# A change to a kernel

A Trainium2 kernel in raw Bass. Each change is traced through the code before it is run; then its result is given, and at the end why.

## The inputs

From the reference program:

~~~python
kernel_name = 'mk_flamingo_gated_d1_seqx_r2_3d3e7c'
~~~

The reference program's inputs, by name, type and shape:

~~~text
x: float32 [8, 224, 1024]
ctx_2048: float32 [8, 750, 1024]
g_xattn: float32 [1]
g_ffn: float32 [1]
L0_xattn_Wq: float32 [1024, 1024]
L0_xattn_Wk: float32 [1024, 1024]
L0_xattn_Wv: float32 [1024, 1024]
L0_ffn_w1: float32 [2816, 1024]
L0_ffn_w2: float32 [2816, 1024]
L0_ffn_w3: float32 [1024, 2816]
~~~

## The kernel

This version passes the check below. Parts that the changes do not touch are left out, as marked.

~~~python
from contextlib import ExitStack
import concourse.bass as bass
from concourse import mybir
ALU = mybir.AluOpType
ACT = mybir.ActivationFunctionType
AX_X = mybir.AxisListType.X
F32 = mybir.dt.float32
F32R = mybir.dt.float32r
F16 = mybir.dt.float16
BF16 = mybir.dt.bfloat16
P = 128
B, S, D = 8, 224, 1024
SK = 750
NH, DH = 32, 32
F = 2816
KC = D // P
TOK = B * S
NT = TOK // P
KT, KW = 6, 125
G, HG = 4, 8
GC = HG * DH
# ... lines 22 to 28 stand in the diff
NL = TOK // LT
FJ = F // P
CH = ((0, 512), (512, 512), (1024, 512), (1536, 256))
MP = 2 * P
NM = TOK // MP
WPAIRS = 3 * FJ // 2
LN_EPS, RMS_EPS, Q_EPS = 1e-5, 1e-6, 1e-8
SCALE = float(DH) ** -0.5
ROOT = float(DH) ** 0.5
LN128 = 4.852030263919617
def wait(eng, sem, n):
    if not isinstance(n, int) or n > 0:
        eng.wait_ge(sem, n)
def flamingo_kernel(nc, x_d, ctx_d, wq_d, wkv_d, wffn_d, gates_d, out_d):
    qst_d = nc.dram_tensor("q_stacks", [G, P, HG, TOK], F16, kind="Internal").ap()
    att_d = nc.dram_tensor("attention", [U, S, GC], F32, kind="Internal").ap()
    x1_d = nc.dram_tensor("x_after_attention", [TOK, D], F32, kind="Internal").ap()
    hid_d = nc.dram_tensor("hidden", [P, FJ, 2, TOK], F16, kind="Internal").ap()
    top = ExitStack()
    def sem(name):
        return top.enter_context(nc.semaphore(name))
    def sb(scope, name, shape, dt):
        return scope.enter_context(nc.sbuf_tensor(name, shape, dt))
    with top:
        ident = sb(top, "ident", [P, P], F32)
        identh = sb(top, "identh", [P, P], F16)
        ones = sb(top, "ones", [P, P], F32)
        mhalf = sb(top, "mhalf", [P, 16], F32)
        mone = sb(top, "mone", [P, HG], F32)
        lneps = sb(top, "lneps", [P, 1], F32)
# ... lines 59 to 65 stand in the diff
        def bank(b, dt=F32):
            v = ps[:, b, :]
            return v if dt == F32 else v.bitcast(dt)
        ab = ExitStack()
# ... lines 70 to 80 left out
        qsq = sb(pa, "qsq", [P, 16, DH], F32)
        qhat = sb(pa, "qhat", [P, 16, DH], F32)
        qnat = sb(pa, "qnat", [P, 2, 16, 4, DH], F16)
        qTs = sb(pa, "qTs", [P, 2, 16, P], F16)
# ... lines 85 to 96 left out
        kst = sb(pb, "kst", [P, 2, HG, SK], F16)
        val = sb(pb, "val", [P, 2, KT, HG, VW], BF16)
        qT = sb(pb, "qT", [P, 2, HG, S], F16)
        pf = sb(pb, "pf", [P, 6, 2 * S], F32)
        phi = sb(pb, "phi", [P, 6, 2, S], F16)
        plo = sb(pb, "plo", [P, 6, 2, S], F16)
        ksq = sb(pb, "ksq", [P, HG, DH], F32)
        khat = sb(pb, "khat", [P, HG, DH], F32)
        knat = sb(pb, "knat", [P, 2, HG, 4, DH], F16)
        vres = sb(pb, "vres", [P, HG, DH], F32)
# ... lines 107 to 113 left out
        gbuf = sb(pb, "gbuf", [P, 2, 2, D], F32)
# ... lines 115 to 157 left out
        gw_in = [sem(f"gw_in{i}") for i in range(2)]
        chi_ready = sem("chi_ready"); clo_ready = sem("clo_ready"); kv_ready = sem("kv_ready")
        ksq_ready = sem("ksq_ready"); kss_ready = sem("kss_ready"); kms_ready = sem("kms_ready")
        krs_ready = sem("krs_ready"); khat_ready = sem("khat_ready"); khi_ready = sem("khi_ready")
        klo_ready = sem("klo_ready"); kT_ready = sem("kT_ready"); kst_ready = sem("kst_ready")
        v1_ready = sem("v1_ready"); vres_ready = sem("vres_ready"); v2_ready = sem("v2_ready")
        v3_ready = sem("v3_ready")
        s_ready = sem("s_ready"); p_ready = sem("p_ready"); phi_ready = sem("phi_ready")
        plo_ready = sem("plo_ready"); pv_done = sem("pv_done"); o_ready = sem("o_ready")
        pool_step = sem("pool_step"); att_ready = sem("att_ready")
        att_saved = [sem(f"att_saved{i}") for i in range(2)]
        gsum_ready = sem("gsum_ready"); gmat_ready = sem("gmat_ready")
# ... lines 170 to 193 left out
        def units(eng, unit, group=None):
# ... lines 195 to 207 left out
            unit(U, 0, U, None, None)
            unit(U + 1, 1, U + 1, None, None)
        def projects(k):
            return k < U
        def attends(k, r, lag):
            return (k >= 2 or (k == 1 and r >= lag)) and k <= U or (k == U + 1 and r < lag)
        def behind(k, t, n):
            if k == 0:
                return t >= n
            return k < U or (k == U and t < n)
        def phase_a_over(eng):
            eng.wait_ge(qTa_ready, 2 * NT)
            eng.wait_ge(qTb_ready, 2 * NT)
            for c in range(2):
                eng.wait_ge(q_saved[c], 32 * NT)
        def phase_b_over(eng):
            for s in range(2):
                eng.wait_ge(att_saved[s], 32 * (U // 2))
            eng.wait_ge(gall_ready, 1)
        block = top.enter_context(nc.Block())
        @block.sync
        def _(sp):
# ... lines 230 to 237 left out
            def save_q(h, i, c):
                sp.wait_ge(qTa_ready, h + 1)
                sp.wait_ge(qTb_ready, h + 1)
                for g in range(2):
                    sp.dma_start(qst_d[2 * c + g, :, :, bass.ds(i * P, P)],
                                 qTs[:, c, HG * g:HG * g + HG, :]).then_inc(q_saved[c], 16)
            def step_a(i, par, last):
                if not last:
# ... lines 246 to 256 stand in the diff
                sp.dma_start(craw[:, slot, :, :], ctx_d[idx, :, :, :]).then_inc(ctx_in[slot], 16)
            def save_att(a, par):
                sp.wait_ge(att_ready, 2 * a + 2)
                for qt, n in enumerate(QROWS):
                    sp.dma_start(att_d[a, qt * P:qt * P + n, :],
                                 oatt[0:n, par, qt, :, :].rearrange("p h d -> p (h d)")
                                 ).then_inc(att_saved[par], 16)
            def unit_b(u, par, k, b, g):
                if projects(k):
                    for t in range(KT):
                        load_ctx(u * KT + t, (par * KT + t) % 3, b * KT + t)
                        if t == 0:
                            if k >= 2:
                                sp.wait_ge(s_ready, (u - 1) * NQ)
                            sp.dma_start(qT[:, par, :, :],
# ... lines 272 to 282 stand in the diff
            def prefetch_w(g):
                sp.wait_ge(wklo_ready, KC * g)
                sp.dma_start(wkraw[:, :, :], wkv_d[g, :, :, :]).then_inc(wk_in, 16)
# ... lines 286 to 302 left out
            unit_b(U, 0, U, None, None)
            unit_b(U + 1, 1, U + 1, None, None)
            phase_b_over(sp)
            def load_l(i, s, b):
                sp.dma_start(cx[:, s, :], x_d.rearrange("i p d -> (i p) d")[bass.ds(i * LT, LT), :]
                             ).then_inc(lx_in[s], 16)
                for g in range(G):
                    sp.dma_start(ca[:, s, GC * g:GC * g + GC],
                                 att_d[g * B + b, LT * s:LT * s + LT, :]).then_inc(lx_in[s], 16)
            def save_x1(i, s):
                sp.wait_ge(x1_ready, i + 1)
                sp.dma_start(x1_d[bass.ds(i * LT, LT), :], ca[:, s, :]).then_inc(x1_saved[s], 16)
# ... lines 315 to 343 left out
            def load_hid(m, par):
                sp.dma_start(hid[:, par, :, :, :], hid_d[:, :, :, bass.ds(m * MP, MP)]).then_inc(hid_in[par], 16)
            def load_x1(m, tt):
                sp.dma_start(x1b[:, tt, :], x1_d[bass.ds(m * MP + tt * P, P), :]).then_inc(x1_in[tt], 16)
            def save_out(m, tt):
                sp.wait_ge(ob_ready, m * 2 + tt + 1)
                sp.dma_start(out_d[bass.ds(m * MP + tt * P, P), :], ob[:, tt, :]).then_inc(out_saved[tt], 16)
# ... lines 351 to 371 left out
        def _(pool):
            pool.memset(ident[:, :], 0.0).then_inc(pool_step, 1)
            pool.memset(identh[:, :], 0.0).then_inc(pool_step, 1)
# ... lines 375 to 378 left out
            pool.memset(rmseps[:, :], DH * RMS_EPS).then_inc(consts_ready, 1)
# ... lines 380 to 384 left out
            def x_rstd(i, par):
                pool.wait_ge(mv_ready, i + 1)
                wait(pool, xrs_ready, i)
                pool.tensor_tensor(vep[:, :], bag[:, par, 1:2], lneps[:, :], ALU.add).then_inc(vep_ready, 1)
                pool.wait_ge(vep_ready, i + 1)
                wait(pool, xn_ready, i - 1)
                pool.tensor_tensor(xrs[:, par, :], vep[:, :], mhalf[:, 0:1], ALU.pow).then_inc(xrs_ready, 1)
            def q_rstd(h):
                pool.wait_ge(qss_ready, h + 1)
                wait(pool, qrs_ready, h)
                pool.tensor_tensor(qms[:, :], qss[:, :], rmseps[:, :], ALU.add).then_inc(qms_ready, 1)
                pool.wait_ge(qms_ready, h + 1)
                wait(pool, qhat_ready, h)
# ... lines 398 to 400 left out
            def step_a(i, par, last):
                q_rstd(2 * i)
                q_rstd(2 * i + 1)
                if not last:
# ... lines 405 to 407 left out
            def k_rstd(T):
                pool.wait_ge(kss_ready, T + 1)
                wait(pool, krs_ready, T)
                pool.tensor_tensor(kms[0:KW, :], kss[0:KW, :], rmseps[0:KW, 0:HG], ALU.add
                                   ).then_inc(kms_ready, 1)
                pool.wait_ge(kms_ready, T + 1)
                wait(pool, khat_ready, T)
                pool.tensor_tensor(krs[0:KW, :], kms[0:KW, :], mhalf[0:KW, 0:HG], ALU.pow
                                   ).then_inc(krs_ready, 1)
            o_step = sem("o_step")
            def attend_out(a, par, qt):
                n = QROWS[qt]
                o = oraw[0:n, par, qt, :, :]
                done = a * 6 + 3 * qt
                if qt == 0:
                    pool.wait_ge(o_ready, a * 8 + 8)
                    wait(pool, att_saved[par], (a - par) * 16)
                wait(pool, att_ready, a * 2 + qt)
                pool.tensor_tensor(osum[0:n, :, :], o[:, :, 0:DH], o[:, :, 2 * DH:3 * DH], ALU.add
                                   ).then_inc(o_step, 1)
                pool.wait_ge(o_step, done + 1)
                pool.tensor_tensor(osum[0:n, :, :], osum[0:n, :, :], o[:, :, DH:2 * DH], ALU.add
                                   ).then_inc(o_step, 1)
                pool.tensor_tensor(oinv[0:n, :], o[:, :, 3 * DH], mone[0:n, :], ALU.pow).then_inc(o_step, 1)
                pool.wait_ge(o_step, done + 3)
                pool.tensor_tensor(oatt[0:n, par, qt, :, :], osum[0:n, :, :],
                                   oinv[0:n, :].unsqueeze(2).to_broadcast([n, HG, DH]), ALU.mult
                                   ).then_inc(att_ready, 1)
            def unit_b(u, par, k, b, g):
# ... lines 437 to 444 stand in the diff
                pool.wait_ge(lmv_ready, i + 1)
                wait(pool, lrs_ready, i)
                pool.tensor_tensor(cve[:, :], cag[:, s, 1:2], lneps[0:LT, :], ALU.add).then_inc(lve_ready, 1)
                pool.wait_ge(lve_ready, i + 1)
                wait(pool, cn_ready, i - 1)
# ... lines 450 to 456 left out
        def _(act):
            act.wait_ge(gates_in, 16)
            act.activation(tanhs[:, :], gates[:, :], ACT.Tanh).then_inc(tanh_ready, 1)
            def x_high(i, par):
                act.wait_ge(xT_ready, i + 1)
                wait(act, q_ready, 2 * (i - 1))
                act.activation(xhi[:, par, :], ps[:, 0:2, :].rearrange("p b n -> p (b n)"), ACT.Copy
                               ).then_inc(xhi_ready, 1)
            x_high(0, 0)
            for kc in range(KC):
                act.wait_ge(wq_in[kc % 4], 16 * (kc // 4 + 1))
                act.activation(wqhi[:, kc, :], wqraw[:, kc % 4, :], ACT.Copy).then_inc(wqhi_ready, 1)
            def w_high(g):
                act.wait_ge(wk_in, g * 16 + 16)
                if not isinstance(g, int):
# ... lines 472 to 478 stand in the diff
                act.activation(qsq[:, :, :], bank(b).rearrange("p (h d) -> p h d", d=DH), ACT.Square
                               ).then_inc(qsq_ready, 1)
            def half_high(h, c):
                act.wait_ge(qhat_ready, h + 1)
                wait(act, qT_ready, h - 1)
                act.activation(qnat[:, c, :, 0:4:2, :],
                               qhat[:, :, :].unsqueeze(2).to_broadcast([P, 16, 2, DH]), ACT.Copy
                               ).then_inc(qhi_ready, 1)
            def half_out(h, i, c):
                act.wait_ge(qT_ready, h + 1)
                if not isinstance(i, int) or i > 0:
                    act.wait_ge(q_saved[c], i * 32)
                act.activation(qTs[:, c, 0:8, :], bank(4 + 2 * c, F16).rearrange("p (h n) -> p h n", n=P),
# ... lines 492 to 508 stand in the diff
                act.wait_ge(ctx_in[slot], use)
                wait(act, kv_ready, T - 1)
                act.activation(chi[:, par, :, :], craw[:, slot, :, :], ACT.Copy).then_inc(chi_ready, 1)
            ctx_high(0, 0, 0, 16)
            def group_b(g):
                if not isinstance(g, int):
                    w_high(g)
            def unit_b(u, par, k, b, g):
                for r in range(NQ):
# ... lines 518 to 553 stand in the diff
                            wait(act, att_ready, (u - 2) * 2)
                        for qt, n in enumerate(QROWS):
                            c0 = 2 * VW * qt
# ... lines 557 to 576 stand in the diff
                act.wait_ge(cn_ready, i + 1)
                if not isinstance(i, int):
                    act.wait_ge(cnT_ready, i - 1)
                act.activation(cnh[:, s, :], cn[:, s, :], ACT.Copy).then_inc(cnh_ready, 1)
            def l_out(i, s):
                act.wait_ge(cnT_ready, i + 1)
                act.activation(xnTh[:, :, bass.ds(i * LT, LT)],
                               bank(4 + 2 * s, F16).rearrange("p (k n) -> p k n", n=P)[:, :, 0:LT], ACT.Copy
# ... lines 585 to 593 left out
            def hidden(j, first):
                for c, (c0, n) in enumerate(CH):
                    m = j * 4 + c
                    act.wait_ge(h_ready, m + 1)
                    wait(act, hf_ready, m - 1)
                    act.activation(sg[:, c % 2, 0:n], bank(c % 2)[:, 0:n], ACT.Sigmoid).then_inc(sg_ready, 1)
                    act.wait_ge(hf_ready, m + 1)
                    if not (first and c < 2):
                        act.wait_ge(hid_saved[c % 2], j * 32 + 16 * (c // 2))
                    act.activation(hh[:, c % 2, 0, 0:n], hf[:, c % 2, 0:n], ACT.Copy).then_inc(hh_ready, 1)
# ... lines 604 to 607 left out
        def _(dve):
            def x_norm(i, par):
                dve.wait_ge(x_in[par], (i - par) * 8 + 16)
                wait(dve, mv_ready, i)
                wait(dve, xn_ready, i - 1)
                for c in range(2):
                    dve.bn_stats(bst[:, c, :], xraw[:, par, 512 * c:512 * c + 512])
                dve.drain()
                dve.bn_aggr(bag[:, par, :], bst[:, :, :]).then_inc(mv_ready, 1)
            def x_norm2(i, par):
                dve.wait_ge(xrs_ready, i + 1)
                wait(dve, xT_ready, i)
                dve.tensor_scalar(xn[:, :], xraw[:, par, :], bag[:, par, 0:1], xrs[:, par, :], ALU.subtract,
                                  ALU.mult).then_inc(xn_ready, 1)
            def x_low(i, par):
                dve.wait_ge(xhi_ready, i + 1)
                dve.tensor_tensor(xlo[:, par, :], ps[:, 0:2, :].rearrange("p b n -> p (b n)"),
                                  xhi[:, par, :].bitcast(F32), ALU.subtract).then_inc(xlo_ready, 1)
            x_norm(0, 0)
            x_norm(1, 1)
            x_norm2(0, 0)
            x_low(0, 0)
            for kc in range(KC):
                dve.wait_ge(wqhi_ready, kc + 1)
# ... lines 632 to 641 stand in the diff
                                         scalar=ROOT, in1=qrs[:, :].unsqueeze(2).to_broadcast([P, 16, DH]),
                                         op0=ALU.mult, op1=ALU.mult).then_inc(qhat_ready, 1)
            def half_low(h, c):
                dve.wait_ge(qhi_ready, h + 1)
                dve.tensor_tensor(qnat[:, c, :, 1:4:2, :],
                                  qhat[:, :, :].unsqueeze(2).to_broadcast([P, 16, 2, DH]),
                                  qnat[:, c, :, 0:4:2, :], ALU.subtract).then_inc(qlo_ready, 1)
            def half_out(h, i, c):
                dve.wait_ge(qT_ready, h + 1)
                if not isinstance(i, int) or i > 0:
                    dve.wait_ge(q_saved[c], i * 32)
                dve.tensor_copy(qTs[:, c, 8:16, :], bank(5 + 2 * c, F16).rearrange("p (h n) -> p h n", n=P)
# ... lines 654 to 674 stand in the diff
                    dve.tensor_tensor(wklo[:, kc, :], wkraw[:, kc, :], wkhi[:, kc, :].bitcast(F32),
                                      ALU.subtract).then_inc(wklo_ready, 1)
            w_low(0)
            phase_a_over(dve)
            dve.memset(val[:, :, :, :, 3 * DH:VW], 1.0).then_inc(v3_ready, 1)
            def ctx_low(T, par, slot):
                dve.wait_ge(chi_ready, T + 1)
                dve.tensor_tensor(clo[:, par, :, :], craw[:, slot, :, :], chi[:, par, :, :].bitcast(F32),
                                  ALU.subtract).then_inc(clo_ready, 1)
# ... lines 684 to 687 left out
            def unit_b(u, par, k, b, g):
                for r in range(NQ):
                    t, j = r // 4, r % 4
                    Tb = u * KT + (t - 1)
# ... lines 692 to 712 stand in the diff
                        wait(dve, s_ready, (u - 1) * NQ if t >= 2 else (u - 2) * NQ)
# ... lines 714 to 749 stand in the diff
            dve.tensor_scalar(thr[:, 0, :], bank(0)[:, 0:3], 1.0 / (F * D), Q_EPS, ALU.mult, ALU.add
                              ).then_inc(thr_step, 1)
            dve.wait_ge(thr_step, 1)
# ... lines 753 to 757 left out
            def l_sum(i, s):
                dve.wait_ge(lx_in[s], (i - s) * 40 + 80)
                dve.scalar_tensor_tensor(out=ca[:, s, :], in0=ca[:, s, :], scalar=tanhs[0:LT, 0:1],
                                         in1=cx[:, s, :], op0=ALU.mult, op1=ALU.add).then_inc(x1_ready, 1)
                dve.wait_ge(x1_ready, i + 1)
                wait(dve, lmv_ready, i)
                wait(dve, cn_ready, i - 1)
# ... lines 765 to 768 left out
            def l_norm(i, s):
# ... lines 770 to 772 left out
                dve.tensor_scalar(cn[:, s, :], ca[:, s, :], cag[:, s, 0:1], crs[:, s, :], ALU.subtract,
                                  ALU.mult).then_inc(cn_ready, 1)
            def l_low(i, s):
# ... lines 776 to 778 left out
                dve.tensor_tensor(cnl[:, s, :], cn[:, s, :], cnh[:, s, :], ALU.subtract).then_inc(cnl_ready, 1)
            def l_out(i, s):
                dve.wait_ge(cnT_ready, i + 1)
                dve.tensor_copy(xnTl[:, :, bass.ds(i * LT, LT)],
                                bank(5 + 2 * s, F16).rearrange("p (k n) -> p k n", n=P)[:, :, 0:LT]
# ... lines 784 to 796 left out
            def quantise(j, pair, s):
                dve.wait_ge(w_in[s], pair * 48 + 48)
                for m in range(3):
                    n = j * 3 + m
                    wait(dve, wquant_ready, n)
# ... lines 802 to 804 left out
                    if m < 2:
                        if m == 0:
                            wait(dve, h_ready, (j - 1) * 4)
# ... lines 808 to 813 left out
            def hidden(j, first):
                for c, (c0, n) in enumerate(CH):
# ... lines 816 to 822 left out
                    dve.tensor_tensor(hh[:, c % 2, 1, 0:n], hf[:, c % 2, 0:n], hh[:, c % 2, 0, 0:n],
                                      ALU.subtract).then_inc(hl_ready, 1)
# ... lines 825 to 833 left out
            def result(m, par, first):
                for tt in range(2):
# ... lines 836 to 840 left out
                    dve.scalar_tensor_tensor(out=ob[:, tt, :], in0=ps[:, b0:b0 + 2, :].rearrange("p b n -> p (b n)"),
                                             scalar=tanhs[:, 1:2], in1=x1b[:, tt, :], op0=ALU.mult,
                                             op1=ALU.add).then_inc(ob_ready, 1)
# ... lines 844 to 848 left out
        def _(pe):
            pe.wait_ge(consts_ready, 7)
            def x_transpose(i):
                pe.wait_ge(xn_ready, i + 1)
                wait(pe, xlo_ready, i)
                for kc in range(KC):
                    mm = pe.transpose(ps[:, kc // 4, (kc % 4) * P:(kc % 4) * P + P],
                                      xn[:, kc * P:kc * P + P], ident[:, :])
                mm.then_inc(xT_ready, 1)
            def q_half(h, i, par, c, first):
                pe.wait_ge(xlo_ready, i + 1)
                wait(pe, qhat_ready, h - 1)
                for kc in range(KC):
                    if first:
                        pe.wait_ge(wqlo_ready, kc + 1)
                    cols = slice(512 * c, 512 * c + 512)
                    for n, (a, w) in enumerate(((xhi, wqhi), (xhi, wqlo), (xlo, wqhi))):
                        mm = pe.matmul(bank(2 + c), a[:, par, kc * P:kc * P + P], w[:, kc, cols],
                                       start=(kc == 0 and n == 0), stop=(kc == KC - 1 and n == 2))
                mm.then_inc(q_ready, 1)
            def q_stack(h, c):
                pe.wait_ge(qlo_ready, h + 1)
                wait(pe, qTa_ready, h - 1)
                wait(pe, qTb_ready, h - 1)
                for n in range(16):
                    b = 4 + 2 * c + n // 8
                    mm = pe.transpose(bank(b, F16)[:, (n % 8) * P:(n % 8) * P + P],
                                      qnat[:, c, n, :, :].rearrange("p a d -> p (a d)"), identh[:, :])
                mm.then_inc(qT_ready, 1)
# ... lines 878 to 892 stand in the diff
                for r in range(NQ):
                    t, j = r // 4, r % 4
                    T = u * KT + t
                    pt = (par * KT + t) % 2
                    if projects(k):
                        if j == 0:
                            pe.wait_ge(clo_ready, T + 1)
                            if k >= 1 or t >= 2:
                                wait(pe, khat_ready, T - 1)
                                wait(pe, vres_ready, T - 1)
                        for kc in (2 * j, 2 * j + 1):
                            if t == 0 and par == 0 and (k == 0 or not isinstance(g, int)):
                                pe.wait_ge(wklo_ready, g * KC + (kc + 1))
                            for n, (a, w) in enumerate(((chi, wkhi), (chi, wklo), (clo, wkhi))):
                                mm = pe.matmul(bank(pt)[0:KW, :], a[:, pt, kc, :], w[:, kc, :],
# ... lines 908 to 922 stand in the diff
                        hd, c = (e % NQ) // 3, e % 3
                        R = (u - 1) * NQ + e
                        if e in (0, 1, 2):
                            pe.wait_ge(kst_ready, (u - 1) * KT + 2 * c + 2)
                        if e == 0:
                            pe.wait_ge(q_in[ap], (u - 1 - ap) * 8 + 16)
                        if not (k == 1 and e < 3):
                            pe.wait_ge(p_ready, R - 2)
                        for n in range(2):
                            kt = 2 * c + n
                            mm = pe.matmul(bank(3 + e % 3)[0:KW, S * n:S * n + S],
                                           kst[:, ap, hd, KW * kt:KW * kt + KW], qT[:, ap, hd, :],
                                           start=True, stop=True)
                        mm.then_inc(s_ready, 1)
                    if attends(k, r, SHIFT + LAG):
                        e = r - SHIFT - LAG
                        ap = 1 - par if e >= 0 else par
                        hd, c = (e % NQ) // 3, e % 3
                        R = (u - 1) * NQ + e
                        sl = e % 6
                        pair = hd // 2
                        if e == 0:
                            pe.wait_ge(v3_ready, u * KT + 1)
                        if e % 6 == 0 and not (k == 1 and e < 12):
                            pe.wait_ge(o_ready, (u - 1) * 8 + 2 * (e // 6) - 2)
                        pe.wait_ge(plo_ready, R + 1)
                        for qt, nq in enumerate(QROWS):
                            c0 = 2 * VW * qt + VW * (hd % 2)
                            o = bank(6 + pair % 2)
                            for n in range(2):
                                kt = 2 * c + n
                                q = slice(P * qt, P * qt + nq)
                                mm = pe.matmul(o[0:nq, c0:c0 + VW], phi[0:KW, sl, n, q], val[0:KW, ap, kt, hd, :],
                                               start=(e % 6 == 0 and qt == 0 and n == 0), stop=False,
                                               skip_group_check=True)
                                mm = pe.matmul(o[0:nq, c0 + DH:c0 + VW], plo[0:KW, sl, n, q],
# ... lines 959 to 964 stand in the diff
            phase_b_over(pe)
            def l_transpose(i, s):
                pe.wait_ge(cnl_ready, i + 1)
# ... lines 968 to 970 left out
                for part, src in enumerate((cnh, cnl)):
                    for kc in range(KC):
                        mm = pe.transpose(bank(4 + 2 * s + part, F16)[:, kc * P:kc * P + LT],
                                          src[:, s, kc * P:kc * P + P], identh[0:LT, 0:LT])
                mm.then_inc(cnT_ready, 1)
# ... lines 976 to 980 left out
            def hidden(j, s, first):
                if first:
                    pe.wait_ge(thr_step, 3)
                pe.wait_ge(wquant_ready, j * 3 + 2)
                for c, (c0, n) in enumerate(CH):
                    if first:
                        pe.wait_ge(xnTh_ready, -(-(c0 + n) // LT))
                        pe.wait_ge(xnTl_ready, -(-(c0 + n) // LT))
                    if not (first and c < 2):
                        pe.wait_ge(hf_ready, j * 4 + c - 1)
                    for m in range(2):
                        o = bank(2 * m + c % 2)[:, 0:n]
                        for kc in range(KC):
                            for part, xt in enumerate((xnTh, xnTl)):
                                mm = pe.matmul(o, w12q[:, s, m, kc, :], xt[:, kc, c0:c0 + n],
                                               start=(kc == 0 and part == 0), stop=(kc == KC - 1 and part == 1))
                    mm.then_inc(h_ready, 1)
# ... lines 998 to 1004 left out
            def result(m, par, first):
                pe.wait_ge(hid_in[par], (m - par) * 8 + 16)
                for tt in range(2):
                    if not first:
                        pe.wait_ge(ob_ready, m * 2 + tt - 3)
                    for c in range(2):
                        for j in range(FJ):
                            for part in range(2):
                                mm = pe.matmul(bank(4 * par + 2 * tt + c),
# ... lines 1014 to 1016 left out
                    mm.then_inc(y_ready, 1)
# ... lines 1018 to 1049 left out
~~~

## The check

Each version is built for the chip and then run in the instruction-level simulator with its race detector on. The run must end, and the outputs must be finite and agree with the reference within bounds. A version can fail by a data race, a semaphore race, a deadlock, NaN or inf, wrong values, a read of memory that it has not written, or a refusal by the build. The simulator fills memory that was never written with NaN and refuses most reads of bytes that still belong to an earlier tile. The race detector takes semaphore waits and drains, with what follows from them, as order. Queue order serves between TensorE's matmuls and transposes, except in the row-tile case below; on another engine it does not order a compute instruction's write after an earlier compute instruction's read, whatever the distance. It also counts as data races, when nothing orders them, two engines on one PSUM bank and 32-partition quadrant, reads included; two matmuls from different row tiles of one tiling mode into one bank and quadrant; and two Pool instructions in which different Q7 cores both read or both write the same 16 partitions, the cores being counted from each operand's start partition. A wait on an engine's compute instruction covers its earlier compute instructions. Most reads of SBUF or PSUM bytes last written under another tensor's name are refused, padding included.

## Change 1, to the kernel above

~~~diff
--- before.py
+++ after.py
@@ -22,7 +22,7 @@
 U = G * B
 NQ = 4 * KT
 VW = 3 * DH + 1
-SHIFT = 4
+SHIFT = 5
 LAG = 3
 QROWS = (P, S - P)
 LT = 112
@@ -59,7 +59,7 @@
         rmseps = sb(top, "rmseps", [P, 16], F32)
         gates = sb(top, "gates", [P, 2], F32)
         tanhs = sb(top, "tanhs", [P, 2], F32)
-        gsum = sb(top, "gsum", [P, WPAIRS], F32)
+        gsum = sb(top, "gsum", [P, 2 * WPAIRS], F32)
         gmat = sb(top, "gmat", [P, 3], F32)
         thr = sb(top, "thr", [P, 3, 3], F32)
         ps = top.enter_context(nc.psum_tensor("ps", [P, 8, 512], F32))
@@ -246,11 +246,11 @@
                     sp.wait_ge(xn_ready, i + 1)
                     sp.dma_start(xraw[:, par, :], x_d[i + 2, :, :]).then_inc(x_in[par], 16)
                 if not (isinstance(i, int) and i == 0):
+                    save_q(2 * i - 2, i - 1, 0)
                     save_q(2 * i - 1, i - 1, 1)
-                save_q(2 * i, i, 0)
             tiles_of_x(sp, step_a)
-            save_q(2 * NT - 1, NT - 1, 1)
             for c in range(2):
+                save_q(2 * NT - 2 + c, NT - 1, c)
                 sp.wait_ge(q_saved[c], 32 * NT)
             def load_ctx(T, slot, idx):
                 wait(sp, clo_ready, T - 2)
@@ -272,11 +272,11 @@
                                          qst_d[g, :, :, bass.ds(b * S, S)]).then_inc(q_in[par], 16)
                         if t == 1:
                             if k >= 2:
-                                sp.wait_ge(gsum_ready, u - 1)
+                                sp.wait_ge(gsum_ready, u * 2 - 2)
                             sp.dma_start(gbuf[:, par, :, :], wffn_d[u, :, :, :]).then_inc(gw_in[par], 16)
                 if k == U:
                     load_ctx(U * KT, 0, 0)
-                    sp.wait_ge(gsum_ready, U - 1)
+                    sp.wait_ge(gsum_ready, 2 * U - 2)
                     sp.dma_start(gbuf[:, 0, :, :], wffn_d[U, :, :, :]).then_inc(gw_in[0], 16)
                 if k >= 2:
                     save_att(u - 2, par)
@@ -437,8 +437,8 @@
                 for t in range(KT):
                     if behind(k, t, 1):
                         k_rstd(u * KT + (t - 1))
-                    if k >= 2 and t in (2, 3):
-                        attend_out(u - 2, par, t - 2)
+                    if k >= 2 and t in (3, 4):
+                        attend_out(u - 2, par, t - 3)
             units(pool, unit_b)
             phase_b_over(pool)
             def l_rstd(i, s):
@@ -472,7 +472,7 @@
                     act.wait_ge(kv_ready, g * (B * KT))
                 for kc in range(KC):
                     act.activation(wkhi[:, kc, :], wkraw[:, kc, :], ACT.Copy).then_inc(wkhi_ready, 1)
-            def half(h, i, c, first):
+            def half(h, c):
                 b = 2 + c
                 act.wait_ge(q_ready, h + 1)
                 wait(act, qss_ready, h)
@@ -492,17 +492,17 @@
                                ACT.Copy).then_inc(qTa_ready, 1)
             def step_a(i, par, last):
                 first = isinstance(i, int) and i == 0
-                half(2 * i, i, 0, first)
-                half_high(2 * i, 0)
-                if not first:
-                    half_out(2 * i - 1, i - 1, 1)
-                half(2 * i + 1, i, 1, first)
-                if not last or last == NT - 2:
-                    x_high(i + 1, 1 - par)
-                half_high(2 * i + 1, 1)
-                half_out(2 * i, i, 0)
+                for c in range(2):
+                    h = 2 * i + c
+                    half(h, c)
+                    if c == 1 and (not last or last == NT - 2):
+                        x_high(i + 1, 1 - par)
+                    if not first:
+                        half_out(h - 2, i - 1, c)
+                    half_high(h, c)
             tiles_of_x(act, step_a)
-            half_out(2 * NT - 1, NT - 1, 1)
+            for c in range(2):
+                half_out(2 * NT - 2 + c, NT - 1, c)
             w_high(0)
             phase_a_over(act)
             def ctx_high(T, par, slot, use):
@@ -518,36 +518,38 @@
                     t, j = r // 4, r % 4
                     Tb = u * KT + (t - 1)
                     pt = (par * KT + t - 1) % 2
+                    vt = (t - 1) % KT
+                    vp = par if t >= 1 else 1 - par
+                    def value_high():
+                        wait(act, pv_done, (u - 1) * NQ - 2 if t == 1 else (u - 1) * NQ if t > 1
+                             else (u - 2) * NQ)
+                        act.activation(val[0:KW, vp, vt, :, DH:2 * DH],
+                                       bank(pt)[0:KW, GC:2 * GC].rearrange("p (h d) -> p h d", d=DH),
+                                       ACT.Copy).then_inc(v1_ready, 1)
                     if j == 0 and behind(k, t, 1):
                         act.wait_ge(kv_ready, Tb + 1)
                         wait(act, kss_ready, Tb)
                         act.activation(ksq[0:KW, :, :],
                                        bank(pt)[0:KW, 0:GC].rearrange("p (h d) -> p h d", d=DH), ACT.Square
                                        ).then_inc(ksq_ready, 1)
+                        if t != 1:
+                            value_high()
                     if j == 1 and projects(k):
                         tn = par * KT + t + 1
                         slot = tn % 3
                         uses = (u - par) * 32 + 16 * (tn // 3 + 1)
                         ctx_high(u * KT + (t + 1), tn % 2, slot, uses)
-                    vt = (t - 1) % KT
-                    vp = par if t >= 1 else 1 - par
-                    if j == 2 and behind(k, t, 1):
+                    if j == 3 and behind(k, t, 1):
+                        act.wait_ge(vres_ready, Tb + 1)
+                        act.activation(val[0:KW, vp, vt, :, 2 * DH:3 * DH], vres[0:KW, :, :], ACT.Copy
+                                       ).then_inc(v2_ready, 1)
                         act.wait_ge(khat_ready, Tb + 1)
-                        wait(act, pv_done, (u - 1) * NQ if t >= 1 else (u - 2) * NQ)
-                        act.activation(val[0:KW, vp, vt, :, DH:2 * DH],
-                                       bank(pt)[0:KW, GC:2 * GC].rearrange("p (h d) -> p h d", d=DH),
-                                       ACT.Copy).then_inc(v1_ready, 1)
                         wait(act, kT_ready, Tb - 1)
                         act.activation(knat[0:KW, pt, :, 0:2, :],
                                        khat[0:KW, :, :].unsqueeze(2).to_broadcast([KW, HG, 2, DH]),
                                        ACT.Copy).then_inc(khi_ready, 1)
-                    if j == 3 and behind(k, t, 1):
-                        act.wait_ge(vres_ready, Tb + 1)
-                        act.activation(val[0:KW, vp, vt, :, 2 * DH:3 * DH], vres[0:KW, :, :], ACT.Copy
-                                       ).then_inc(v2_ready, 1)
-                    if r % 6 == 1 and attends(k, r, SHIFT + LAG + 1):
-                        w = (r - 8) // 6
-                        pair_i = (u - 1) * 4 + w
+                    if r % 6 == 2 and attends(k, r, 14):
+                        w = (r - 14) // 6
                         pr, op = (w % 4), (par if w < 0 else 1 - par)
                         act.wait_ge(pv_done, (u - 1) * NQ + 6 * w + 6)
                         if w == 0:
@@ -557,20 +559,25 @@
                             act.activation(oraw[0:n, op, qt, 2 * pr:2 * pr + 2, :],
                                            bank(6 + pr % 2)[0:n, c0:c0 + 2 * VW].rearrange(
                                                "p (h d) -> p h d", d=VW), ACT.Copy).then_inc(o_ready, 1)
+                    if attends(k, r, SHIFT + 1):
+                        e = r - SHIFT - 1
+                        R = (u - 1) * NQ + e
+                        act.wait_ge(p_ready, R + 1)
+                        if not (k == 1 and e < 6):
+                            act.wait_ge(pv_done, R - 5)
+                        act.activation(phi[0:KW, e % 6, :, :],
+                                       pf[0:KW, e % 6, :].rearrange("p (t n) -> p t n", t=2), ACT.Copy
+                                       ).then_inc(phi_ready, 1)
                     if attends(k, r, SHIFT):
-                        R = (u - 1) * NQ + (r - SHIFT)
-                        sl = (r - SHIFT) % 6
+                        e = r - SHIFT
+                        R = (u - 1) * NQ + e
                         act.wait_ge(s_ready, R + 1)
-                        if not (k == 1 and r - SHIFT < 6):
+                        if not (k == 1 and e < 6):
                             act.wait_ge(plo_ready, R - 5)
-                        act.activation(pf[0:KW, sl, :], bank(3 + sl % 3)[0:KW, 0:2 * S], ACT.Exp,
+                        act.activation(pf[0:KW, e % 6, :], bank(3 + e % 3)[0:KW, 0:2 * S], ACT.Exp,
                                        bias=LN128, scale=SCALE).then_inc(p_ready, 1)
-                        act.wait_ge(p_ready, R + 1)
-                        if not (k == 1 and r - SHIFT < 6):
-                            act.wait_ge(pv_done, R - 5)
-                        act.activation(phi[0:KW, sl, :, :],
-                                       pf[0:KW, sl, :].rearrange("p (t n) -> p t n", t=2), ACT.Copy
-                                       ).then_inc(phi_ready, 1)
+                    if j == 1 and t == 1 and behind(k, t, 1):
+                        value_high()
             units(act, unit_b, group_b)
             phase_b_over(act)
             def l_high(i, s):
@@ -632,10 +639,11 @@
                 dve.tensor_tensor(wqlo[:, kc, :], wqraw[:, kc % 4, :], wqhi[:, kc, :].bitcast(F32),
                                   ALU.subtract).then_inc(wqlo_ready, 1)
             x_norm2(1, 1)
-            def half(h, c):
+            def half_sums(h):
                 dve.wait_ge(qsq_ready, h + 1)
                 wait(dve, qrs_ready, h)
                 dve.tensor_reduce(qss[:, :], qsq[:, :, :], AX_X, ALU.add).then_inc(qss_ready, 1)
+            def half_norm(h, c):
                 dve.wait_ge(qrs_ready, h + 1)
                 wait(dve, qlo_ready, h)
                 dve.scalar_tensor_tensor(out=qhat[:, :, :], in0=bank(2 + c).rearrange("p (h d) -> p h d", d=DH),
@@ -654,21 +662,24 @@
                                 ).then_inc(qTb_ready, 1)
             def step_a(i, par, last):
                 first = isinstance(i, int) and i == 0
-                half(2 * i, 0)
-                if not first:
-                    half_out(2 * i - 1, i - 1, 1)
-                half_low(2 * i, 0)
-                half(2 * i + 1, 1)
-                if not last or last == NT - 2:
-                    x_low(i + 1, 1 - par)
-                if not last:
-                    x_norm(i + 2, par)
-                half_low(2 * i + 1, 1)
-                half_out(2 * i, i, 0)
+                for c in range(2):
+                    h = 2 * i + c
+                    half_sums(h)
+                    if not (first and c == 0):
+                        half_low(h - 1, 1 - c)
+                    if c == 1 and (not last or last == NT - 2):
+                        x_low(i + 1, 1 - par)
+                    if not first:
+                        half_out(h - 2, i - 1, c)
+                    if c == 1 and not last:
+                        x_norm(i + 2, par)
+                    half_norm(h, c)
                 if not last:
                     x_norm2(i + 2, par)
             tiles_of_x(dve, step_a)
-            half_out(2 * NT - 1, NT - 1, 1)
+            half_low(2 * NT - 1, 1)
+            for c in range(2):
+                half_out(2 * NT - 2 + c, NT - 1, c)
             def w_low(g):
                 for kc in range(KC):
                     dve.wait_ge(wkhi_ready, g * KC + (kc + 1))
@@ -692,21 +703,34 @@
                     pt = (par * KT + t - 1) % 2
                     vt = (t - 1) % KT
                     vp = par if t >= 1 else 1 - par
+                    if j == 0 and behind(k, t, 2):
+                        dve.wait_ge(khi_ready, Tb)
+                        dve.tensor_tensor(knat[0:KW, 1 - pt, :, 2:4, :],
+                                          khat[0:KW, :, :].unsqueeze(2).to_broadcast([KW, HG, 2, DH]),
+                                          knat[0:KW, 1 - pt, :, 0:2, :], ALU.subtract).then_inc(klo_ready, 1)
                     if j == 0 and behind(k, t, 1):
                         dve.wait_ge(ksq_ready, Tb + 1)
                         wait(dve, krs_ready, Tb)
                         dve.tensor_reduce(kss[0:KW, :], ksq[0:KW, :, :], AX_X, ALU.add).then_inc(kss_ready, 1)
+                    if j == (2 if t == 1 else 1) and behind(k, t, 1):
+                        dve.wait_ge(v1_ready, Tb + 1)
+                        if k or t > 1:
+                            dve.wait_ge(v3_ready, Tb + 1)
+                        dve.tensor_tensor(vres[0:KW, :, :],
+                                          bank(pt)[0:KW, GC:2 * GC].rearrange("p (h d) -> p h d", d=DH),
+                                          val[0:KW, vp, vt, :, DH:2 * DH], ALU.subtract
+                                          ).then_inc(vres_ready, 1)
                     if j == 1 and projects(k):
                         tn = par * KT + t + 1
                         ctx_low(u * KT + (t + 1), tn % 2, tn % 3)
-                    if j == 1 and behind(k, t, 1):
+                    if j == 2 and behind(k, t, 1):
                         dve.wait_ge(krs_ready, Tb + 1)
                         wait(dve, klo_ready, Tb)
                         dve.scalar_tensor_tensor(
                             out=khat[0:KW, :, :], in0=bank(pt)[0:KW, 0:GC].rearrange("p (h d) -> p h d", d=DH),
                             scalar=ROOT, in1=krs[0:KW, :].unsqueeze(2).to_broadcast([KW, HG, DH]),
                             op0=ALU.mult, op1=ALU.mult).then_inc(khat_ready, 1)
-                    if j == 1 and behind(k, t, 2):
+                    if j == 2 and behind(k, t, 2):
                         tt = (t - 2) % KT
                         kp = par if t >= 2 else 1 - par
                         dve.wait_ge(kT_ready, Tb)
@@ -714,36 +738,25 @@
                         dve.tensor_copy(kst[:, kp, :, tt * KW:tt * KW + KW],
                                         bank(2, F16).rearrange("p (h n) -> p h n", n=P)[:, :, 0:KW]
                                         ).then_inc(kst_ready, 1)
-                    if j == 2 and behind(k, t, 1):
-                        dve.wait_ge(v1_ready, Tb + 1)
-                        if k or t > 1:
-                            dve.wait_ge(v3_ready, Tb + 1)
-                        dve.tensor_tensor(vres[0:KW, :, :],
-                                          bank(pt)[0:KW, GC:2 * GC].rearrange("p (h d) -> p h d", d=DH),
-                                          val[0:KW, vp, vt, :, DH:2 * DH], ALU.subtract
-                                          ).then_inc(vres_ready, 1)
-                        dve.wait_ge(khi_ready, Tb + 1)
-                        dve.tensor_tensor(knat[0:KW, pt, :, 2:4, :],
-                                          khat[0:KW, :, :].unsqueeze(2).to_broadcast([KW, HG, 2, DH]),
-                                          knat[0:KW, pt, :, 0:2, :], ALU.subtract).then_inc(klo_ready, 1)
                     if j == 3 and behind(k, t, 1):
                         dve.wait_ge(v2_ready, Tb + 1)
                         dve.tensor_tensor(val[0:KW, vp, vt, :, 0:DH], vres[0:KW, :, :],
                                           val[0:KW, vp, vt, :, 2 * DH:3 * DH], ALU.subtract
                                           ).then_inc(v3_ready, 1)
-                    if r == 15 and k <= U:
-                        dve.wait_ge(gw_in[par], (u - par) * 8 + 16)
-                        dve.tensor_reduce(gsum[:, bass.ds(u, 1)], gbuf[:, par, :, :].rearrange("p a n -> p (a n)"),
-                                          AX_X, ALU.add, apply_absolute_value=True).then_inc(gsum_ready, 1)
-                    if attends(k, r, SHIFT):
-                        R = (u - 1) * NQ + (r - SHIFT)
-                        sl = (r - SHIFT) % 6
-                        dve.wait_ge(phi_ready, R + 1)
-                        dve.tensor_tensor(plo[0:KW, sl, :, :],
-                                          pf[0:KW, sl, :].rearrange("p (t n) -> p t n", t=2),
-                                          phi[0:KW, sl, :, :], ALU.subtract).then_inc(plo_ready, 1)
+                    if r in (7, 15) and k <= U:
+                        a = r // 8
+                        if a == 0:
+                            dve.wait_ge(gw_in[par], (u - par) * 8 + 16)
+                        dve.tensor_reduce(gsum[:, bass.ds(u * 2 + a, 1)], gbuf[:, par, a, :], AX_X, ALU.add,
+                                          apply_absolute_value=True).then_inc(gsum_ready, 1)
+                    if attends(k, r, SHIFT + 1):
+                        e = r - SHIFT - 1
+                        dve.wait_ge(phi_ready, (u - 1) * NQ + e + 1)
+                        dve.tensor_tensor(plo[0:KW, e % 6, :, :],
+                                          pf[0:KW, e % 6, :].rearrange("p (t n) -> p t n", t=2),
+                                          phi[0:KW, e % 6, :, :], ALU.subtract).then_inc(plo_ready, 1)
             units(dve, unit_b, group_b)
-            dve.wait_ge(gsum_ready, WPAIRS)
+            dve.wait_ge(gsum_ready, 2 * WPAIRS)
             dve.tensor_reduce(gmat[:, :], gsum[:, :].rearrange("p (m n) -> p m n", m=3), AX_X, ALU.add
                               ).then_inc(gmat_ready, 1)
             dve.wait_ge(gall_ready, 1)
@@ -878,15 +891,15 @@
             x_transpose(0)
             def step_a(i, par, last):
                 first = isinstance(i, int) and i == 0
-                q_half(2 * i, i, par, 0, first)
-                if not first:
-                    q_stack(2 * i - 1, 1)
-                if not last or last == NT - 2:
-                    x_transpose(i + 1)
-                q_half(2 * i + 1, i, par, 1, False)
-                q_stack(2 * i, 0)
+                for c in range(2):
+                    q_half(2 * i + c, i, par, c, first and c == 0)
+                    if not first:
+                        q_stack(2 * i - 2 + c, c)
+                    if c == 0 and (not last or last == NT - 2):
+                        x_transpose(i + 1)
             tiles_of_x(pe, step_a)
-            q_stack(2 * NT - 1, 1)
+            for c in range(2):
+                q_stack(2 * NT - 2 + c, c)
             phase_a_over(pe)
             pe.wait_ge(v3_ready, 1)
             def unit_b(u, par, k, b, g):
@@ -908,15 +921,6 @@
                                                start=(kc == 0 and n == 0), stop=(kc == KC - 1 and n == 2))
                         if j == 3:
                             mm.then_inc(kv_ready, 1)
-                    if j == 0 and behind(k, t, 2):
-                        pn = pt
-                        pe.wait_ge(klo_ready, T - 1)
-                        wait(pe, kst_ready, T - 2)
-                        for h in range(HG):
-                            mm = pe.transpose(bank(2, F16)[:, h * P:h * P + KW],
-                                              knat[0:KW, pn, h, :, :].rearrange("p a d -> p (a d)"),
-                                              identh[0:KW, 0:KW])
-                        mm.then_inc(kT_ready, 1)
                     if attends(k, r, SHIFT):
                         e = r - SHIFT
                         ap = 1 - par if e >= 0 else par
@@ -959,6 +963,15 @@
                                                val[0:KW, ap, kt, hd, DH:VW], start=False,
                                                stop=(e % 6 == 5 and n == 1), skip_group_check=True)
                         mm.then_inc(pv_done, 1)
+                    if j == 1 and behind(k, t, 2):
+                        pn = pt
+                        pe.wait_ge(klo_ready, T - 1)
+                        wait(pe, kst_ready, T - 2)
+                        for h in range(HG):
+                            mm = pe.transpose(bank(2, F16)[:, h * P:h * P + KW],
+                                              knat[0:KW, pn, h, :, :].rearrange("p a d -> p (a d)"),
+                                              identh[0:KW, 0:KW])
+                        mm.then_inc(kT_ready, 1)
             units(pe, unit_b)
             pe.wait_ge(gmat_ready, 1)
             pe.matmul(bank(0)[:, 0:3], ones[:, :], gmat[:, :], start=True, stop=True).then_inc(gall_ready, 1)
~~~

### Trace

1. Hunks in order.
 - `SHIFT` goes from 4 to 5; `gsum` grows to `[P, 2 * WPAIRS]`.
 - SP phase A saves `qTs[:, c]` one tile later.
 - SP phase B waits for `gsum_ready` at doubled counts.
 - Pool's `attend_out` moves to t = 3, 4.
 - ACT phase A (`half`, `half_out`, `half_high`) is reordered.
 - ACT phase B: `value_high`, v2/khi at j = 3, evacuation at `r % 6 == 2`, `phi` one trip after `Exp`.
 - DVE phase A: `half` splits into `half_sums` and `half_norm`.
 - DVE phase B: klo moves to the next j = 0, vres to j = 1 (j = 2 for t = 1), khat/kst to j = 2, gsum to two halves, plo to e = r - 6.
 - PE: the q order changes, and the K transpose into bank 2 moves to j = 1 after PV.

2. Phase A, banks 2 and 3. PE's `q_half(h)` waits for `qhat_ready` h - 1, so half h - 2 has left bank 2 + c. `half_norm` follows `qrs_ready`, which follows `qss_ready` and `qsq_ready`, so ACT's Square precedes DVE's read. Single-buffered `qhat`: `half_norm(h)` waits for `qlo_ready` h, and `half_low(h - 1)` waited for `qhi_ready` h. Both readers are closed.

3. Phase A, `qnat` and banks 4 to 7. `half_high(h, c)` waits for `qT_ready` h - 1, so the transpose of h - 2 is finished. `q_stack(h - 2)` waits for `qTa_ready` and `qTb_ready` h - 3, which releases the bank pair used by h - 4. Does the order cycle at h = 2? PE does `q_half(2)` (qhat 1), then `q_stack(0)` (qlo 1, from DVE's trip h = 1). ACT's `half_out(0)` needs qT 1 and DVE's `half_norm(2)` needs qlo 2. No cycle appears. `tiles_of_x` is left out, so which trips have a symbolic i cannot be read.

4. `gsum`. WPAIRS = 33, so there are 66 columns; u runs 0 to 32, and `u * 2 + a` fills 0 to 65. `m=3` then gives 22 columns per matrix, the doubled form of 11. SP's `u * 2 - 2` equals both halves of units 0 to u - 2, the last users of `gbuf[:, par]`. The final wait is 66. The counts agree.

5. K and V chain. Tile Tb's Square precedes `value_high` on ACT; vres waits for `v1_ready`; khat comes after vres on DVE. So bank pt has one reader at a time, and PE's next projection waits for khat and vres at T - 1. `knat[1 - pt]` in klo is the slot of tile Tb - 1; khat(Tb) waits for `klo_ready` Tb. The transpose waits for `klo_ready` T - 1 and `kst_ready` T - 2. For `value_high` at t = 1, the count (u - 1)·24 - 2 covers e = 21, the last c = 0 read of value tile 0 in unit u - 2. That early release is exact.

6. Score pipeline. Score e waits for `p_ready` R - 2 (bank 3 + e % 3 free). `phi` waits for `p_ready` R + 1 and `pv_done` R - 5. `plo` waits for `phi_ready`, PV waits for `plo_ready`. Evacuation: w = -2, -1, 0, 1 at r = 2, 8, 14, 20, after PV trips r = 1, 7, 13, 19. PE's `o_ready` count at e = 0 is (u - 1)·8 - 2, given by w = -2. These close.

7. The changed `SHIFT` also moves the trip on which a unit's last score is issued. Which waits name that score? SP's `unit_b` at t = 0 has
`if k >= 2: sp.wait_ge(s_ready, (u - 1) * NQ)` before the load of `qT[:, par]`. Only after it does SP's loop reach t = 1 and `load_ctx(u * KT + t, ...)`. Take u = 2, k = 2, par = 0: SP loads context tile 12, then waits for `s_ready` ≥ 24.

8. When does `s_ready` reach 24? It counts scores. Unit 1 issues e = r - 5 for r = 5 to 23, which is 19 scores. Unit 2 issues one per trip from r = 0: R = 24 + (r - 5), so r = 0, 1, 2, 3 bring the count to 20, 21, 22, 23. The 24th is at r = 4. With SHIFT = 4 the 24th was at r = 3, within t = 0.

9. What must PE pass at r = 4? Here t = 1, j = 0, T = 2·6 + 1 = 13, and `projects(2)` holds. Before the score in the same trip stands `pe.wait_ge(clo_ready, T + 1)`, that is 14. So the low half of context tile 13 must exist first.

10. Who makes it? DVE's `ctx_low(u * KT + (t + 1), ...)` at t = 0, j = 1 makes tile 13 after `chi_ready` 14. ACT's `ctx_high` for tile 13 has tn = 1, slot 1, and waits for `ctx_in[1]` ≥ (2 - 0)·32 + 16·(0 + 1) = 80. Slot 1 received tiles 1, 4, 7, 10, hence 64; the fifth load, tile 13, brings 80. That load is SP's t = 1 trip, behind the `s_ready` wait.

11. Could tile 13 be loaded elsewhere? Some SP lines are left out. Yet the count 80 is exactly one load per tile through `unit_b`: 12 tiles per pair of units over 3 slots give 64 per slot. `load_ctx(T)` also waits for `clo_ready` T - 2, the release of tile T - 3, which fits T being the tile loaded. An extra earlier load would upset these counts. No hunk moves the qT wait or this load.

12. The circle is closed: SP waits for score 24; PE holds score 24 behind `clo_ready` 14; DVE waits for `chi_ready` 14; ACT waits for `ctx_in[1]` 80; SP has not issued that DMA. ACT stands at r = 1 of unit 2, so `Exp` stops there too and PE may stall even before r = 4. No schedule escapes, since each queue is issued in order.

13. Weighing. Phase A, the K/V chain, the evacuation and gsum hold up on the printed lines, and no race was found earlier. The circle at unit 2 is certain on every schedule and is expected to stop the run there: a deadlock.

Verdict before the run: it deadlocks (chance of passing: 3 in 100).

### Result

The version deadlocked.

~~~text
DeadlockException: Deadlock detected!
simulate(): machine quiescent with 23 timeline(s) still parked — deadlock:
  core 0 I-1604: parked on SemWait { wait: SyncWait { sync_type: semaphore, id: 145, ant_name: Some("kss_ready"), wait_mode: sem_ge_imm, wait_value: Some(13), wait_reg: None }, receive_overhead_ns: 8 }
  core 0 I-221: parked on SemWait { wait: SyncWait { sync_type: semaphore, id: 157, ant_name: Some("s_ready"), wait_mode: sem_ge_imm, wait_value: Some(24), wait_reg: None }, receive_overhead_ns: 0 }
  core 0 I-2594: parked on SemWait { wait: SyncWait { sync_type: semaphore, id: 135, ant_name: Some("ctx_in1"), wait_mode: sem_ge_imm, wait_value: Some(80), wait_reg: None }, receive_overhead_ns: 4 }
  core 0 I-5234: parked on SemWait { wait: SyncWait { sync_type: semaphore, id: 141, ant_name: Some("chi_ready"), wait_mode: sem_ge_imm, wait_value: Some(14), wait_reg: None }, receive_overhead_ns: 7 }
  core 0 I-8366: parked on SemWait { wait: SyncWait { sync_type: semaphore, id: 160, ant_name: Some("plo_ready"), wait_mode: sem_ge_imm, wait_value: Some(20), wait_reg: None }, receive_overhead_ns: 29 }
[cut]
~~~

## Trying a fix

Steps 7 to 12 found this. I-221 is SP waiting for `s_ready` 24; I-2594 is ACT at `ctx_in1` 80, and I-5234 is DVE at `chi_ready` 14. SP must issue context tile 13 before that wait, so the `qT` load moves to t = 1.

~~~diff
--- before.py
+++ after.py
@@ -266,5 +266,5 @@
                     for t in range(KT):
                         load_ctx(u * KT + t, (par * KT + t) % 3, b * KT + t)
-                        if t == 0:
+                        if t == 1:
                             if k >= 2:
                                 sp.wait_ge(s_ready, (u - 1) * NQ)
~~~

Tile 13 is then queued before SP waits for score 24, which PE issues at r = 4 with tile 13 and no later one. The count still protects `qT[:, par]`, and PE needs the new contents only one unit later. Tile 14 and the `gbuf` load now follow r = 4; their first users stand at r = 5 and r = 7. Left-out SP lines and a race after unit 2 remain the risk. Chance of passing: 83 in 100.

The patched version passed the check.

The run confirms the cause and agrees with the 83: the patched version passes, though it was not run on a chip. The patch cures the fault: it keeps `SHIFT = 5` and every count, and SP still waits for the old readers of `qT[:, par]`. It gives up only an earlier place for the `qT` load, now behind t = 1's context load. Tile 14 and `gbuf` stay behind the score wait, as before.

## Why change 1 failed

Each queue passes its waits in program order, so a wait must not stand ahead of a load that its own count needs. The Trainium skill's page "DMA: Bandwidth & Descriptors" has a semaphore wait take place on the issuing sequencer, before the DMA is dispatched. With `SHIFT = 4` the Exp that unit 0's last score needed came at r = 0, and the `plo` at r = 23 of unit 1, both before tile 13 was asked for. No other printed increment opens these waits, so a chip would hang as well (not run).

The trace in hindsight. The verdict was right, and steps 7 to 12 decided it. One line of step 1 is too broad: only the c = 0 save of `qTs` moves one tile later, since `save_q(2 * i - 1, i - 1, 1)` already stood there; the verdict does not rest on it. Step 12 puts PE behind `clo_ready` 14 but allows that it "may stall even before r = 4"; the message settles this: `plo_ready` 20 is R = 19, so r = 3. Step 11's doubt about an unseen earlier load of tile 13 is settled by ACT still waiting. Step 3 rested on the left-out `tiles_of_x`; phase A did not deadlock. The later trips of step 6 were first reached by the patched version, which passed.

To carry over. When a software pipeline's lag grows, recompute on which trip each waited-for count is reached. Then check that the queue holding that wait does not still owe, behind it, a load or other step on which that count depends through any chain of waits. Trip numbers alone do not decide it, since the queues may stand on different trips: with `SHIFT = 4` ACT asked for tile 13 at r = 1, before score 24 at r = 3, yet that score did not depend on it.
